# A change to a kernel

A Trainium2 kernel in Tile for eight cores. Each change is traced through the code before it is run; then its result is given, and at the end why.

## The inputs

From the reference program:

~~~python
kernel_name = 'mk_decoder_postln_d1_seqx_r4_5dc5e0'
~~~

The reference program's inputs, by name, type and shape, before any split over the cores:

~~~text
x: bfloat16 [4, 512, 256]
ctx_512: bfloat16 [4, 512, 128]
L0_attn_emb_weight: bfloat16 [32, 16]
L0_attn_qkv_w: bfloat16 [3072, 256]
L0_attn_o_w: bfloat16 [256, 1024]
L0_xattn_Wk: bfloat16 [256, 256]
L0_xattn_bk: bfloat16 [256]
L0_xattn_Wq: bfloat16 [256, 256]
L0_xattn_bq: bfloat16 [256]
L0_xattn_Wv: bfloat16 [256, 256]
L0_xattn_bv: bfloat16 [256]
L0_xattn_Wck: bfloat16 [128, 256]
L0_xattn_bck: bfloat16 [256]
L0_xattn_Wcq: bfloat16 [256, 256]
L0_xattn_bcq: bfloat16 [256]
L0_xattn_Wcv: bfloat16 [128, 256]
L0_xattn_bcv: bfloat16 [256]
L0_xattn_Wp: bfloat16 [256, 256]
L0_xattn_bp: bfloat16 [256]
L0_ffn_W1: bfloat16 [256, 64]
L0_ffn_b1: bfloat16 [64]
L0_ffn_W2: bfloat16 [64, 8]
L0_ffn_b2: bfloat16 [8]
L0_ffn_Wa: bfloat16 [8, 256, 1024]
L0_ffn_Wb: bfloat16 [8, 1024, 256]
~~~

## The kernel

This version passes the check below.

~~~python
import numpy as np
from concourse import mybir, bass
from concourse.masks import make_identity
from concourse.replica_groups import get_hbm_peer
FP = mybir.dt.float32
BF = mybir.dt.bfloat16
U32 = mybir.dt.uint32
AF = mybir.ActivationFunctionType
ALU = mybir.AluOpType
AX = mybir.AxisListType
EPS = 1e-5
FIRST = [0, 1, 2, 3, 4, 5, 6, 7, 8, 12, 16, 23, 32, 46, 64, 91]
def input_shard_spec():
    return {}
def bucket_onehot():
    oh = np.zeros((32, 768), np.float32)
    for u in range(768):
        rel = 511 - u
        d = sum(1 for f in FIRST if f <= abs(rel)) - 1
        oh[(16 if rel > 0 else 0) + d, u] = 1.0
    import ml_dtypes
    return oh.astype(ml_dtypes.bfloat16).view(np.uint16).view(np.float32)
def kernel(tc, ins, outs):
    nc = tc.nc
    out = outs[0]
    W = {k[3:] if k.startswith("L0_") else k: v for k, v in ins.items()}
    PE, DVE, ACT, POOL, SP = nc.tensor, nc.vector, nc.scalar, nc.gpsimd, nc.sync
    with tc.sbuf_pool(name="c", bufs=1) as cp, tc.sbuf_pool(name="w", bufs=4) as wp, tc.sbuf_pool(name="P", bufs=6) as pP, \
            tc.psum_pool(name="pS", bufs=2) as pS, tc.psum_pool(name="pO", bufs=2) as pO, \
            tc.psum_pool(name="pM", bufs=2) as pM, tc.manual_schedule():
        def T(shape, dt, name, tag=None):
            return cp.tile(shape, dt, name=name, tag=tag or name)
        def psM(shape, dt=FP):
            return pM.tile(shape, dt, name="m", tag="m")
        ohp = T([32, 384], FP, "ohp")
        oh_dram = nc.inline_tensor(bucket_onehot(), name="oh_dram")
        POOL.dma_start(out=ohp[:], in_=oh_dram[:, :])
        ohb = ohp[:].bitcast(BF)
        emb16 = T([32, 16], BF, "emb16")
        POOL.dma_start(out=emb16[:], in_=W["attn_emb_weight"][:, :])
        spid = SP.partition_id()
        b, hf = spid // 2, spid % 2
        apid = ACT.partition_id()
        ahf = apid % 2
        wnat = []
        for sec in range(3):
            t = T([128, 4, 256], BF, f"wnat{sec}")
            ACT.dma_start(out=t[:], in_=W["attn_qkv_w"][bass.ds(ahf * 512 + sec * 1024, 512)].rearrange("(t p) f -> p t f", p=128))
            wnat.append(t)
        xsb = T([128, 4, 256], BF, "xsb")
        SP.dma_start(out=xsb[:], in_=W["x"][bass.ds(b, 1)].rearrange("o (t p) f -> p (o t) f", p=128))
        ohb = ohp[:].bitcast(BF)
        junk = T([128, 512], BF, "junk")
        DVE.memset(junk[:], 0.0)
        dpid = DVE.partition_id()
        dhf = dpid % 2
        emb = T([32, 8], BF, "emb")
        DVE.tensor_copy(emb[:], emb16[:, bass.ds(dhf * 8, 8)])
        jp = psM([128, 512])
        def warm(n):
            for _ in range(n):
                PE.matmul(jp[:], junk[:, 0:128], junk[:], start=True, stop=True)
        warm(8)
        ident = T([128, 128], BF, "ident")
        make_identity(nc, ident[:])
        dcol = T([32, 128], BF, "dcol")
        POOL.tensor_tensor(dcol[:], ohb[:, 0:1].broadcast_to([32, 128]), ohb[:, 767:768].broadcast_to([32, 128]), ALU.subtract)
        V1 = T([128, 4, 8, 65], BF, "V1")
        POOL.memset(V1[:, :, :, 64:65], 1.0)
        ones_r = T([1, 512], BF, "ones_r")
        POOL.memset(ones_r[:], 1.0)
        ident2 = T([128, 128], BF, "ident2")
        ones_f = T([1, 128], FP, "ones_f")
        mcol = T([128, 1], BF, "mcol")
        epsc = T([128, 2], FP, "epsc")
        mhalf = T([128, 2], FP, "mhalf")
        tri = T([128, 128], BF, "tri")
        def late_consts():
            POOL.memset(epsc[:], EPS)
            POOL.memset(mhalf[:], -0.5)
            POOL.memset(mcol[:], 1.0 / 512)
            POOL.memset(ones_f[:], 1.0)
            POOL.memset(tri[:], 1.0)
            POOL.affine_select(out=tri[:], in_=tri[:], pattern=[[1, 128]], compare_op=ALU.is_ge, fill=0.0, base=0, channel_multiplier=-1)
            POOL.tensor_scalar(ident2[:], ident[:], 2.0, None, ALU.mult)
        xT = T([128, 2, 512], BF, "xT")
        def evac(eng, dst, src):
            if eng is ACT:
                ACT.copy(dst, src)
            else:
                DVE.tensor_copy(dst, src)
        def transposes(blocks):
            pt = psM([128, len(blocks) * 128], BF)
            for i, blk in enumerate(blocks):
                PE.transpose(pt[:, 128 * i:128 * i + 128], blk, ident[:])
            return pt
        def transpose_into(dst, blocks, eng):
            pt = transposes(blocks)
            evac(eng, dst, pt[:])
        wT = [T([128, 2, 512], BF, f"wT{sec}") for sec in range(3)]
        def wtrans(sec, eng):
            transpose_into(wT[sec][:].rearrange("p a b -> p (a b)"), [wnat[sec][:, i, c * 128:c * 128 + 128] for c in range(2) for i in range(4)], eng)
        QT = [T([128, 512], BF, f"QT{p}") for p in range(4)]
        KT = [T([128, 512], BF, f"KT{p}") for p in range(4)]
        def proj_one(dst, w, p, eng):
            pt = psM([128, 512])
            for c in range(2):
                PE.matmul(pt[:], w[:, c, p * 128:p * 128 + 128], xT[:, c, :], start=c == 0, stop=c == 1)
            evac(eng, dst[:], pt[:])
        def proj_q(p, eng=DVE):
            proj_one(QT[p], wT[0], p, eng)
        def proj_k(p, eng=DVE):
            proj_one(KT[p], wT[1], p, eng)
        def proj_v(t, eng=DVE):
            pt = psM([128, 512])
            for c in range(2):
                PE.matmul(pt[:], xT[:, c, t * 128:t * 128 + 128], wT[2][:, c, :], start=c == 0, stop=c == 1)
            evac(eng, V1[:, t, :, 0:64], pt[:].rearrange("p (h d) -> p h d", d=64))
        st = pS.tile([128, 2, 512], FP, name="S", tag="S")
        for i in range(2):
            PE.matmul(st[0:8, i, 0:384], emb[:], ohb[:, 384 * i:384 * i + 384], start=True, stop=True)
        PE.matmul(st[:, 0, 384:392], dcol[:], emb[:], start=True, stop=True)
        nfar = T([8, 1], FP, "nfar")
        DVE.tensor_scalar(nfar[:], st[0:8, 1, 383:384], -1.0, None, ALU.mult)
        tbl = T([8, 2, 384], BF, "tbl")
        ACT.activation(tbl[:], st[0:8, :, 0:384], AF.Exp, bias=nfar[:])
        cfar = T([128, 2, 8], FP, "cfar")
        for i in range(2):
            ACT.activation(cfar[:, i, :], st[:, 0, 384:392], AF.Exp, scale=1.0 - 2 * i)
        E = T([128, 8, 640], BF, "E")
        tflat = tbl[:].rearrange("p a b -> p (a b)")
        for h in range(8):
            sl = tflat[h:h + 1, 127:767]
            SP.dma_start(out=E[:, h, :], in_=bass.AP(sl.tensor, sl.offset, [list(sl.ap[0]), [-1, 128], [1, 640]]))
        transpose_into(xT[:].rearrange("p a b -> p (a b)"), [xsb[:, t, c * 128:c * 128 + 128] for c in range(2) for t in range(4)], DVE)
        warm(2)
        wtrans(0, DVE)
        warm(1)
        proj_q(0, ACT)
        wtrans(1, DVE)
        warm(2)
        proj_k(0, DVE)
        wtrans(2, ACT)
        V1c = T([128, 2, 8, 65], BF, "V1c")
        E2 = T([128, 8, 96], BF, "E2")
        def far_right(p):
            for h in (2 * p, 2 * p + 1):
                POOL.tensor_scalar(V1c[:, :, h, :], V1[:, 2:4, h, :], cfar[:, 0, h:h + 1], None, ALU.mult)
                POOL.tensor_scalar(E2[:, h, :], E[:, h, 288:384], cfar[:, 1, h:h + 1], None, ALU.mult)
        ctxn = T([128, 4, 128], BF, "ctxn")
        SP.dma_start(out=ctxn[:], in_=W["ctx_512"][bass.ds(b, 1)].rearrange("o (t p) f -> p (o t) f", p=128))
        xw = {}
        for n in ("Wck", "Wcv"):
            xw[n] = T([128, 1, 144], BF, n)
            POOL.memset(xw[n][:, :, 128:144], 0.0)
            SP.dma_start(out=xw[n][:, 0, 0:128], in_=W["xattn_" + n][:, bass.ds(hf * 128, 128)])
        for n in ("Wq", "Wk", "Wv", "Wcq"):
            xw[n] = T([128, 2, 144], BF, n)
            POOL.memset(xw[n][:, :, 128:144], 0.0)
            SP.dma_start(out=xw[n][:, :, 0:128], in_=W["xattn_" + n][:, bass.ds(hf * 128, 128)].rearrange("(t p) f -> p t f", p=128))
        brow = T([1, 4, 144], BF, "brow")
        POOL.memset(brow[:, :, 128:144], 0.0)
        for i, n in enumerate(("bq", "bk", "bcq", "bck")):
            SP.dma_start(out=brow[0:1, i, 0:128], in_=W["xattn_" + n][bass.ds(hf * 128, 128)].rearrange("(o f) -> o f", o=1))
        bvr = T([1, 2, 256], BF, "bvr")
        for i, n in enumerate(("bv", "bcv")):
            SP.dma_start(out=bvr[0:1, i, :], in_=W["xattn_" + n][:].rearrange("(o f) -> o f", o=1))
        ow = T([128, 2, 2, 512], BF, "ow")
        for i in range(2):
            half = hf if i == 0 else 1 - hf
            SP.dma_start(out=ow[:, i, :, :], in_=W["attn_o_w"][:, bass.ds(half * 512, 512)].rearrange("(t p) f -> p t f", p=128))
        wpn = T([128, 2, 256], BF, "wpn")
        SP.dma_start(out=wpn[:], in_=W["xattn_Wp"][:, :].rearrange("(t p) f -> p t f", p=128))
        wpj = T([128, 2, 256], BF, "wpj")
        for i in range(2):
            half = hf if i == 0 else 1 - hf
            SP.dma_start(out=wpj[:, i, :], in_=W["xattn_Wp"][bass.ds(half * 128, 128)])
        bp = T([1, 256], BF, "bp")
        SP.dma_start(out=bp[:], in_=W["xattn_bp"][:].rearrange("(o f) -> o f", o=1))
        w1b = T([128, 2, 64], BF, "w1b")
        SP.dma_start(out=w1b[:], in_=W["ffn_W1"][:, :].rearrange("(t p) f -> p t f", p=128))
        w2b = T([64, 8], BF, "w2b")
        SP.dma_start(out=w2b[:], in_=W["ffn_W2"][:, :])
        b12 = T([1, 72], BF, "b12")
        SP.dma_start(out=b12[:, 0:64], in_=W["ffn_b1"][:].rearrange("(o f) -> o f", o=1))
        SP.dma_start(out=b12[:, 64:72], in_=W["ffn_b2"][:].rearrange("(o f) -> o f", o=1))
        def slots(ap, h):
            return bass.AP(ap.tensor, ap.offset, [list(ap.ap[0]), [16, h], [1, 32]])
        xp = {n: T([128, xw[n].shape[1], 8, 32], BF, n + "p") for n in ("Wck", "Wcq", "Wk", "Wq")}
        bpd = T([1, 4, 8, 32], BF, "bpd")
        w1f = T([128, 2, 64], FP, "w1f")
        w2f = T([64, 8], FP, "w2f")
        b12f = T([1, 72], FP, "b12f")
        def pad_bias():
            for i in range(4):
                POOL.tensor_copy(bpd[:, i], slots(brow[0:1, i, :], 8))
        def pad_w(n):
            for c in range(xw[n].shape[1]):
                POOL.tensor_copy(xp[n][:, c], slots(xw[n][:, c, :], 8))
        def pad_weights():
            POOL.tensor_copy(w1f[:], w1b[:])
            POOL.tensor_copy(w2f[:], w2b[:])
            POOL.tensor_copy(b12f[:], b12[:])
        wa = T([128, 8, 2, 1024], BF, "wa")
        wb = T([128, 8, 8, 256], BF, "wb")
        pieces = []
        for z in range(8):
            for c in range(2):
                pieces.append((wa[:, z, c], W["ffn_Wa"][z, 128 * c:128 * c + 128]))
            for c in range(2):
                pieces.append((wb[:, z, 4 * c:4 * c + 4], W["ffn_Wb"][z, 512 * c:512 * c + 512].rearrange("(t p) f -> p t f", p=128)))
        sync_dep = mybir.DependencyInfo(mybir.DependencyClass.Sync, mybir.DependencyReason.DATA)
        def load_piece(after):
            if pieces:
                d, src = pieces.pop(0)
                i = SP.dma_start(out=d, in_=src)
                tc.add_manual_dep(i.ins, after.ins.name, sync_dep, reason="pace")
        rec = T([128, 96], FP, "rec")
        aT = [[[T([128, 2, 256], BF, f"aT{o}{q}{g}") for g in range(2)] for q in range(2)] for o in range(2)]
        yT = [[T([128, 256], BF, f"yT{o}{q}") for q in range(2)] for o in range(2)]
        omine = T([128, 2, 256], BF, "omine")
        oall = T([128, 8, 2, 256], BF, "oall")
        okm = T([128, 2], BF, "okm")
        okall = T([128, 8, 2], BF, "okall")
        shared = [t[:] for q in range(2) for t in aT[1][q]] + [t[:] for t in yT[1]] + [oall[:], okall[:]]
        x1 = T([128, 4, 256], BF, "x1", "wnat0")
        x1T = T([128, 2, 512], BF, "x1T", "wnat1")
        x2 = T([128, 4, 256], BF, "x2")
        x2T = T([128, 2, 512], BF, "x2T", "wnat2")
        owT = T([128, 8, 256], BF, "owT")
        with tc.collective(replica_groups=[list(range(8))], shared_outs=shared, sems=8) as cc:
            def psend(dst, src, sem):
                for arm in tc.SwitchCoreId([mybir.EngineType.Pool], n=128):
                    info = get_hbm_peer(arm.pa)
                    cc.remote_dma(dst, src, remote_sem=sem, pid=info.peer_pid, routing_id=info.peer_routing_id, dma_engine_mask=info.peer_dma_mask)
                cc.wait_inc(sem, 16, acquire=[dst])
            class Tile1:
                def __init__(self, qh, p, j):
                    self.qh, self.p, self.j = qh, p, j
                    self.plain = p == 0
                def S(self):
                    qh, p, j = self.qh, self.p, self.j
                    self.s = pS.tile([128, 2, 512], FP, name="S", tag="S")
                    for s in range(2):
                        kt = 2 * j + 1 - s
                        for i in range(2):
                            PE.matmul(self.s[:, i, 256 * s:256 * s + 256], KT[p][64 * i:64 * i + 64, kt * 128:kt * 128 + 128],
                                      QT[p][64 * i:64 * i + 64, qh * 256:qh * 256 + 256], start=True, stop=True)
                def X(self):
                    self.P = pP.tile([128, 2, 512], BF, name="P", tag="P")
                    return ACT.activation(self.P[:], self.s[:], AF.Exp, scale=0.125)
                def M(self):
                    qh, p, j, P = self.qh, self.p, self.j, self.P
                    c0 = qh * 256 - 128 * (2 * j + 1) + 384
                    if qh == 1 and j == 0:
                        v = P[:, :, 0:96]
                        DVE.tensor_tensor(v, v, E[:, 2 * p:2 * p + 2, c0:c0 + 96], ALU.mult)
                    elif qh == 0 and j == 1 and not self.plain:
                        v = P[:, :, 416:512]
                        DVE.tensor_tensor(v, v, E2[:, 2 * p:2 * p + 2, :], ALU.mult)
                    else:
                        e = E[:, 2 * p:2 * p + 2, c0:c0 + 256]
                        e = bass.AP(e.tensor, e.offset, [list(e.ap[0]), list(e.ap[1]), [128, 2], [1, 256]])
                        v = P[:].rearrange("p i (s f) -> p i s f", s=2)
                        DVE.tensor_tensor(v, v, e, ALU.mult)
                def PV(self):
                    qh, p, j, P = self.qh, self.p, self.j, self.P
                    if j == 0:
                        po_l1[0] = pO.tile([128, 2, 2, 65], FP, name="O", tag="O")
                    po = po_l1[0]
                    for s in range(2):
                        kt = 2 * j + 1 - s
                        v = V1c[:, kt - 2] if qh == 0 and j == 1 and not self.plain else V1[:, kt]
                        for i in range(2):
                            for qt in range(2):
                                PE.matmul(po[:, qt, i, :], P[:, i, 256 * s + 128 * qt:256 * s + 128 * qt + 128], v[:, 2 * p + i, :],
                                          start=(j == 0 and s == 0 and i == 0 and qt == 0), stop=(j == 1 and s == 1 and i == 1 and qt == 1), skip_group_check=True)
                def end0(self):
                    if self.j == 0:
                        return
                    po = po_l1[0]
                    o = (self.qh * 4 + self.p) * 4
                    rv = rec[:, o:o + 4].rearrange("p (t i) -> p t i", t=2)
                    DVE.reciprocal(rv, po[:, :, :, 64])
                    self.a = wp.tile([128, 2, 2, 64], BF, name="a", tag="a")
                    DVE.tensor_tensor(self.a[:], po[:, :, :, 0:64], rv.unsqueeze(3).broadcast_to([128, 2, 2, 64]), ALU.mult)
                def end1(self):
                    if self.j == 0:
                        return
                    qh, p = self.qh, self.p
                    pt = transposes([self.a[:, t].rearrange("p i d -> p (i d)") for t in range(2)])
                    DVE.tensor_copy(aT[0][qh][p // 2][:, p % 2, :], pt[:])
                    if p % 2:
                        g = p // 2
                        psend(aT[1][qh][g][:], aT[0][qh][g][:], cc.sems[qh * 2 + g])
            po_l1 = [None]
            def ln_a(po):
                stt = wp.tile([128, 2, 6], FP, name="bs", tag="bs")
                mv = wp.tile([128, 2, 2], FP, name="mv", tag="mv")
                rs = wp.tile([128, 2], FP, name="rs", tag="rs")
                for t in range(2):
                    DVE.bn_stats(stt[:, t, :], po[:, t, :])
                for t in range(2):
                    DVE.bn_aggr(mv[:, t, :], stt[:, t, :])
                POOL.tensor_tensor(rs[:], mv[:, :, 1], epsc[:], ALU.add)
                POOL.tensor_tensor(rs[:], rs[:], mhalf[:], ALU.pow)
                return po, mv, rs
            def ln_b(st, dst):
                po, mv, rs = st
                for t in range(2):
                    DVE.tensor_scalar(dst[:, t, :], po[:, t, :], mv[:, t, 0:1], rs[:, t:t + 1], ALU.subtract, ALU.mult)
            def to_T(src, dst, qh):
                pt = transposes([src[:, 2 * qh + t, c * 128:c * 128 + 128] for c in range(2) for t in range(2)])
                DVE.tensor_copy(dst[:, :, qh * 256:qh * 256 + 256], pt[:].rearrange("p (c t) -> p c t", c=2))
            held = {}
            def l1_out_a(qh):
                po = psM([128, 2, 256])
                for t in range(2):
                    PE.matmul(po[:, t, :], ident[:], xsb[:, 2 * qh + t, :], start=t == 0, stop=False, skip_group_check=True)
                for o in range(2):
                    for f in range(4):
                        for t in range(2):
                            PE.matmul(po[:, t, :], aT[o][qh][f // 2][:, f % 2, t * 128:t * 128 + 128], owT[:, o * 4 + f, :],
                                      start=False, stop=(o == 1 and f == 3 and t == 1), skip_group_check=True)
                held[1, qh] = ln_a(po)
            def l1_out_b(qh):
                ln_b(held[1, qh], x1[:, 2 * qh:2 * qh + 2, :])
            def owt(half, eng=DVE):
                transpose_into(owT[:, 4 * half:4 * half + 4, :].rearrange("p a b -> p (a b)"),
                               [ow[:, half, c, i * 128:i * 128 + 128] for i in range(4) for c in range(2)], eng)
            ctxT = T([128, 512], BF, "ctxT")
            QT2 = [T([128, 2, 256], BF, f"QT2{q}") for q in range(2)]
            KT2 = [T([128, 2, 256], BF, f"KT2{q}") for q in range(2)]
            QC2 = [T([128, 2, 256], BF, f"QC2{q}") for q in range(2)]
            KC2 = T([128, 2, 512], BF, "KC2")
            V2 = T([128, 4, 8, 17], BF, "V2")
            VC2 = T([128, 4, 8, 17], BF, "VC2")
            POOL.memset(V2[:, :, :, 16:17], 1.0)
            POOL.memset(VC2[:, :, :, 16:17], 1.0)
            bcol = T([128, 8], FP, "bcol")
            crow = T([1, 256], BF, "crow")
            def ctx_t():
                transpose_into(ctxT[:], [ctxn[:, t, :] for t in range(4)], DVE)
            bvc = T([128, 2], BF, "bvc")
            def ctx_bias():
                pt = psM([128, 512])
                for i, n in enumerate(("Wq", "Wk", "Wcq", "Wck")):
                    for g in range(2):
                        PE.matmul(pt[:, 2 * i + g:2 * i + g + 1], bpd[0:1, i, 4 * g:4 * g + 4, :].rearrange("p h d -> p (h d)"), ones_r[:, 0:1], start=True, stop=True)
                for c in range(2):
                    for i in range(2):
                        PE.matmul(pt[:, 8 + c:9 + c], bvr[0:1, i, 128 * c:128 * c + 128], ones_r[:, 0:1], start=i == 0, stop=i == 1)
                DVE.tensor_copy(bcol[:], pt[:, 0:8])
                DVE.tensor_copy(bvc[:], pt[:, 8:10])
            def ctx_crow():
                pc = psM([128, 512])
                for c in range(2):
                    PE.matmul(pc[0:1, 0:256], bvc[:, c:c + 1], wpn[:, c, :], start=c == 0, stop=False)
                PE.matmul(pc[0:1, 0:256], ones_r[:, 0:1], bp[:], start=False, stop=True)
                DVE.tensor_copy(crow[:], pc[0:1, 0:256])
            def ctx_k(g):
                pt = psM([128, 512])
                PE.matmul(pt[:], xp["Wck"][:, 0, 4 * g:4 * g + 4, :].rearrange("p h d -> p (h d)"), ctxT[:], start=True, stop=True)
                DVE.tensor_scalar(KC2[:, g, :], pt[:], bcol[:, 6 + g:7 + g], None, ALU.add)
            def ctx_v():
                pt = psM([128, 4, 128])
                for t in range(4):
                    PE.matmul(pt[:, t, :], ctxT[:, t * 128:t * 128 + 128], xw["Wcv"][:, 0, 0:128], start=True, stop=True)
                DVE.tensor_copy(VC2[:, :, :, 0:16], pt[:].rearrange("p t (h d) -> p t h d", d=16))
            def proj2(qh, n):
                q0 = qh * 256
                bi, dst = {"Wcq": (2, QC2), "Wq": (0, QT2), "Wk": (1, KT2)}[n]
                pt = psM([128, 2, 256])
                for g in range(2):
                    for c in range(2):
                        PE.matmul(pt[:, g, :], xp[n][:, c, 4 * g:4 * g + 4, :].rearrange("p h d -> p (h d)"), x1T[:, c, q0:q0 + 256], start=c == 0, stop=c == 1)
                for g in range(2):
                    DVE.tensor_scalar(dst[qh][:, g, :], pt[:, g, :], bcol[:, 2 * bi + g:2 * bi + g + 1], None, ALU.add)
            def proj2_v(qh):
                q0 = qh * 256
                pt = psM([128, 2, 128])
                for t in range(2):
                    for c in range(2):
                        PE.matmul(pt[:, t, :], x1T[:, c, q0 + t * 128:q0 + t * 128 + 128], xw["Wv"][:, c, 0:128], start=c == 0, stop=c == 1)
                DVE.tensor_copy(V2[:, 2 * qh:2 * qh + 2, :, 0:16], pt[:].rearrange("p t (h d) -> p t h d", d=16))
            po_l2 = [None]
            ysb = [wp.tile([128, 2, 2, 4, 16], BF, name="ysb", tag="ysb") for _ in range(2)]
            class Tile2:
                def __init__(self, qh, g, hp, kind, blocks, masked, first, last):
                    self.qh, self.g, self.hp, self.kind, self.blocks, self.masked, self.first, self.last = qh, g, hp, kind, blocks, masked, first, last
                def S(self):
                    qh, g = self.qh, self.g
                    self.s = pS.tile([128, 2, 512], FP, name="S", tag="S")
                    PE.matmul(self.s[:, 0, 0:384], junk[:, 0:128], junk[:, 0:384], start=True, stop=True)
                    for (kt, ql, qu, c0) in self.blocks:
                        for i in range(2):
                            hs = (2 * self.hp + i) * 32
                            if self.kind == "s":
                                lh = KT2[kt // 2][hs:hs + 16, g, (kt % 2) * 128:(kt % 2) * 128 + 128]
                                rh = QT2[qh][hs:hs + 16, g, ql:qu]
                            else:
                                lh = KC2[hs:hs + 16, g, kt * 128:kt * 128 + 128]
                                rh = QC2[qh][hs:hs + 16, g, ql:qu]
                            PE.matmul(self.s[:, i, c0:c0 + qu - ql], lh, rh, start=True, stop=True)
                def X(self):
                    b = self.blocks[-1]
                    n = b[3] + b[2] - b[1]
                    self.P = pP.tile([128, 2, 512], BF, name="P", tag="P")
                    return ACT.activation(self.P[:, :, 0:n], self.s[:, :, 0:n], AF.Exp, scale=0.25)
                def M(self):
                    if self.masked:
                        v = self.P[:].rearrange("p i (s f) -> p i s f", s=2)[:, :, :, 0:128]
                        DVE.tensor_tensor(v, v, tri[:].unsqueeze(1).unsqueeze(1).broadcast_to([128, 2, 2, 128]), ALU.mult)
                def PV(self):
                    if self.first:
                        po_l2[0] = pO.tile([128, 2, 4, 2, 17], FP, name="O", tag="O")
                    po = po_l2[0]
                    n = 0
                    last_kt = self.blocks[-1][0]
                    for (kt, ql, qu, c0) in self.blocks:
                        for i in range(2):
                            h = 4 * self.g + 2 * self.hp + i
                            for qt in range(ql // 128, qu // 128):
                                c = c0 + qt * 128 - ql
                                PE.matmul(po[:, qt, 2 * self.hp + i, 0 if self.kind == "s" else 1, :], self.P[:, i, c:c + 128],
                                          (V2 if self.kind == "s" else VC2)[:, kt, h, :], start=self.first and n == 0,
                                          stop=self.last and kt == last_kt and i == 1, skip_group_check=True)
                                n += 1
                def end0(self):
                    if not self.last:
                        return
                    po = po_l2[0]
                    o = 32 + (self.qh * 2 + self.g) * 16
                    rv = rec[:, o:o + 16].rearrange("p (a b c) -> p a b c", a=2, b=4)
                    DVE.reciprocal(rv, po[:, :, :, :, 16])
                    yy = wp.tile([128, 2, 4, 2, 16], BF, name="yy", tag="yy")
                    DVE.tensor_tensor(yy[:], po[:, :, :, :, 0:16], rv.unsqueeze(4).broadcast_to([128, 2, 4, 2, 16]), ALU.mult)
                    DVE.tensor_tensor(ysb[self.qh][:, :, self.g], yy[:, :, :, 0], yy[:, :, :, 1], ALU.add)
                def end1(self):
                    if not self.last or self.g == 0:
                        return
                    qh = self.qh
                    pt = transposes([ysb[qh][:, t].rearrange("p g h d -> p (g h d)") for t in range(2)])
                    DVE.tensor_copy(yT[0][qh][:], pt[:])
                    psend(yT[1][qh][:], yT[0][qh][:], cc.sems[4 + qh])
            def l2_out_a(qh):
                po = psM([128, 2, 256])
                for t in range(2):
                    PE.matmul(po[:, t, :], ident[:], x1[:, 2 * qh + t, :], start=t == 0, stop=False, skip_group_check=True)
                    PE.matmul(po[:, t, :], ones_r[:, 0:128], crow[:], start=False, stop=False, skip_group_check=True)
                for o in range(2):
                    for t in range(2):
                        PE.matmul(po[:, t, :], yT[o][qh][:, t * 128:t * 128 + 128], wpj[:, o, :], start=False, stop=(o == 1 and t == 1), skip_group_check=True)
                held[2, qh] = ln_a(po)
            def l2_out_b(qh):
                ln_b(held[2, qh], x2[:, 2 * qh:2 * qh + 2, :])
            tiles = [Tile1(qh, p, j) for qh in range(2) for p in range(4) for j in range(2)]
            for qh in range(2):
                for g in range(2):
                    kinds = [("c", [(0, 0, 256, 0), (1, 0, 256, 256)], False), ("c", [(2, 0, 256, 0), (3, 0, 256, 256)], False)]
                    if qh == 1:
                        kinds.append(("s", [(0, 0, 256, 0), (1, 0, 256, 256)], False))
                    kinds.append(("s", [(2 * qh, 0, 256, 0), (2 * qh + 1, 128, 256, 256)], True))
                    for hp in range(2):
                        for n, (kind, blocks, masked) in enumerate(kinds):
                            tiles.append(Tile2(qh, g, hp, kind, blocks, masked, hp == 0 and n == 0, hp == 1 and n == len(kinds) - 1))
            N = len(tiles)
            fill = {n: [] for n in range(N + 4)}
            def at(n, f, *a):
                fill[n].append(lambda: f(*a))
            at(0, proj_q, 1, DVE)
            at(0, proj_k, 1, DVE)
            at(0, proj_v, 0, ACT)
            at(0, proj_v, 1, DVE)
            at(1, proj_v, 2, ACT)
            at(1, proj_v, 3, DVE)
            at(1, lambda: [far_right(p) for p in range(1, 4)])
            at(2, proj_q, 2, ACT)
            at(2, proj_k, 2, DVE)
            at(2, pad_bias)
            at(6, pad_w, "Wck")
            at(6, pad_w, "Wcq")
            at(8, pad_w, "Wk")
            at(8, pad_w, "Wq")
            at(20, pad_weights)
            at(4, proj_q, 3, DVE)
            at(4, proj_k, 3, DVE)
            at(6, owt, 0, DVE)
            at(7, owt, 1, DVE)
            at(9, ctx_bias)
            at(9, ctx_t)
            at(10, ctx_k, 0)
            at(10, l1_out_a, 0)
            at(11, l1_out_b, 0)
            at(12, to_T, x1, x1T, 0)
            at(12, proj2, 0, "Wcq")
            at(13, ctx_v)
            at(13, proj2, 0, "Wk")
            at(14, proj2, 0, "Wq")
            at(14, proj2_v, 0)
            at(15, ctx_k, 1)
            at(16, ctx_crow)
            at(20, l1_out_a, 1)
            at(21, l1_out_b, 1)
            at(22, to_T, x1, x1T, 1)
            at(23, proj2, 1, "Wcq")
            at(24, proj2, 1, "Wk")
            at(25, proj2, 1, "Wq")
            at(26, proj2_v, 1)
            at(33, l2_out_a, 0)
            at(34, l2_out_b, 0)
            at(35, to_T, x2, x2T, 0)
            late_consts()
            tiles[0].S()
            for n in range(N + 3):
                if n + 1 < N:
                    tiles[n + 1].S()
                if n < N:
                    x = tiles[n].X()
                    if n >= 3:
                        load_piece(x)
                if 1 <= n <= N:
                    tiles[n - 1].PV()
                    tiles[n - 1].end0()
                if n < N:
                    tiles[n].M()
                if 2 <= n <= N + 1:
                    tiles[n - 2].end1()
                for f in fill[n]:
                    f()
            l2_out_a(1)
            l2_out_b(1)
            to_T(x2, x2T, 1)
            ok1 = T([128, 96], FP, "ok1")
            ok2 = T([128, 96], FP, "ok2")
            POOL.tensor_scalar(ok1[:], rec[:], 1e-30, None, ALU.is_ge)
            POOL.tensor_scalar(ok2[:], rec[:], 1e30, None, ALU.is_le)
            POOL.tensor_tensor(ok1[:], ok1[:], ok2[:], ALU.mult)
            okr = T([128, 1], FP, "okr")
            DVE.tensor_reduce(okr[:], ok1[:], axis=AX.X, op=ALU.min)
            DVE.tensor_copy(okm[:], okr[:].broadcast_to([128, 2]))
            cc.remote_dma_broadcast_einops(okall[:], okm[:], remote_sem=cc.sems[6], repeat="R p f -> S p R f")
            cc.wait_inc(cc.sems[6], 16, acquire=[okall[:]])
            x2o = T([128, 2, 256], BF, "x2o")
            x2To = T([128, 2, 256], BF, "x2To")
            DVE.tensor_copy(x2To[:], x2T[:, :, bass.ds(dhf * 256, 256)])
            DVE.tensor_copy(x2o[:], x2[:, bass.ds(dhf * 2, 2), :])
            pr = psM([128, 512])
            for c in range(2):
                for t in range(4):
                    PE.matmul(pr[:, c:c + 1], x2[:, t, c * 128:c * 128 + 128], mcol[:], start=t == 0, stop=t == 3)
            pool_T = T([128, 2], FP, "poolT")
            DVE.tensor_copy(pool_T[:], pr[:, 0:2])
            ph = psM([128, 512])
            for c in range(2):
                PE.matmul(ph[0:64, 0:1], w1f[:, c, :], pool_T[:, c:c + 1], start=c == 0, stop=False)
            PE.matmul(ph[0:64, 0:1], b12f[:, 0:64], ones_f[:, 0:1], start=False, stop=True)
            hb = T([64, 128], FP, "hb")
            ACT.activation(hb[:], ph[0:64, 0:1].broadcast_to([64, 128]), AF.Tanh)
            pl = psM([128, 512])
            PE.matmul(pl[:, 0:8], hb[:], w2f[:], start=True, stop=False)
            PE.matmul(pl[:, 0:8], ones_f[:], b12f[:, 64:72], start=False, stop=True)
            lg = T([128, 8], FP, "lg")
            DVE.tensor_copy(lg[:], pl[:, 0:8])
            top = T([128, 8], FP, "top")
            DVE.max(top[:], lg[:])
            tix = T([128, 8], U32, "tix")
            DVE.max_index(tix[:], top[:], lg[:])
            ntop = T([128, 1], FP, "ntop")
            DVE.tensor_scalar(ntop[:], top[:, 0:1], -1.0, None, ALU.mult)
            tw = T([128, 4], FP, "tw")
            ACT.activation(tw[:, 0:3], top[:, 0:3], AF.Exp, bias=ntop[:], accum_out=tw[:, 3:4])
            rw = T([128, 1], FP, "rw")
            DVE.reciprocal(rw[:], tw[:, 3:4])
            twn = T([128, 3], FP, "twn")
            DVE.tensor_scalar(twn[:], tw[:, 0:3], rw[:], None, ALU.mult)
            waz, wbz = [], []
            for z in range(3):
                r = DVE.value_load(tix[0:1, z:z + 1], min_val=0, max_val=7)
                ta = T([128, 2, 1024], BF, f"waz{z}", ("ow", "V1", "E")[z])
                DVE.tensor_copy(ta[:].rearrange("p c f -> p (c f)"), wa[:, bass.ds(r, 1)].rearrange("p o c f -> p (o c f)"))
                tb = T([128, 8, 256], BF, f"wbz{z}", ("owT", "wbz1", "wbz2")[z])
                DVE.tensor_scalar(tb[:].rearrange("p c f -> p (c f)"), wb[:, bass.ds(r, 1)].rearrange("p o c f -> p (o c f)"), twn[:, z:z + 1], None, ALU.mult)
                waz.append(ta)
                wbz.append(tb)
            acc = [pO.tile([128, 512], FP, name="O", tag="O") for _ in range(2)]
            for t in range(2):
                PE.matmul(acc[t][:, 0:256], ident2[:], x2o[:, t, :], start=True, stop=False)
            for z in range(3):
                for fh in range(2):
                    S = pS.tile([128, 2, 512], FP, name="S", tag="S")
                    for k in range(4):
                        f = fh * 4 + k
                        for c in range(2):
                            PE.matmul(S[:, k // 2, (k % 2) * 256:(k % 2) * 256 + 256], waz[z][:, c, f * 128:f * 128 + 128], x2To[:, c, :], start=c == 0, stop=c == 1)
                    hT = pP.tile([128, 4, 256], BF, name="P", tag="P")
                    ACT.activation(hT[:].rearrange("p a b -> p (a b)"), S[:].rearrange("p a b -> p (a b)"), AF.Gelu_apprx_tanh)
                    for k in range(4):
                        f = fh * 4 + k
                        for t in range(2):
                            PE.matmul(acc[t][:, 0:256], hT[:, k, t * 128:t * 128 + 128], wbz[z][:, f, :], start=False, stop=(z == 2 and f == 7))
            for t in range(2):
                stt = wp.tile([128, 6], FP, name="bs", tag="bs")
                mv = wp.tile([128, 2], FP, name="mv", tag="mv")
                rs = wp.tile([128, 1], FP, name="rs", tag="rs")
                DVE.bn_stats(stt[:], acc[t][:, 0:256])
                DVE.bn_aggr(mv[:], stt[:])
                POOL.tensor_tensor(rs[:], mv[:, 1:2], epsc[:, 0:1], ALU.add)
                POOL.tensor_tensor(rs[:], rs[:], mhalf[:, 0:1], ALU.pow)
                DVE.tensor_scalar(omine[:, t, :], acc[t][:, 0:256], mv[:, 0:1], rs[:], ALU.subtract, ALU.mult)
            cc.remote_dma_broadcast_einops(oall[:], omine[:], remote_sem=cc.sems[7], repeat="R p t f -> S p R t f")
            cc.wait_inc(cc.sems[7], 16, acquire=[oall[:]])
        SP.dma_start(out=out[:, :, :].rearrange("b (h t p) f -> p (b h) t f", h=2, p=128), in_=oall[:])
~~~

## The check

Each version is built for the chip and then run in the instruction-level simulator with its race detector on. The run must end, and the outputs must be finite and agree with the reference within bounds. A version can fail by a data race, a semaphore race, a deadlock, NaN or inf, wrong values, a read of memory that it has not written, or a refusal by the build. The simulator fills memory that was never written with NaN and refuses most reads of bytes that still belong to an earlier tile. Tile gives a tile its slot at its first write; tiles of one tag take their slots in the order in which the code first writes them, while other ready work may be reordered; a deadlock over slots is found when the kernel is built.

## Change 1, to the kernel above

~~~diff
--- before.py
+++ after.py
@@ -56,7 +56,7 @@
         dhf = dpid % 2
         emb = T([32, 8], BF, "emb")
         DVE.tensor_copy(emb[:], emb16[:, bass.ds(dhf * 8, 8)])
-        jp = psM([128, 512])
+        jp = pO.tile([128, 512], FP, name="O", tag="O")
         def warm(n):
             for _ in range(n):
                 PE.matmul(jp[:], junk[:, 0:128], junk[:], start=True, stop=True)
@@ -89,17 +89,19 @@
                 ACT.copy(dst, src)
             else:
                 DVE.tensor_copy(dst, src)
-        def transposes(blocks):
-            pt = psM([128, len(blocks) * 128], BF)
+        def transposes(blocks, ps=psM):
+            pt = ps([128, len(blocks) * 128], BF)
             for i, blk in enumerate(blocks):
                 PE.transpose(pt[:, 128 * i:128 * i + 128], blk, ident[:])
             return pt
-        def transpose_into(dst, blocks, eng):
-            pt = transposes(blocks)
+        def psO(shape, dt=FP):
+            return pO.tile(shape, dt, name="O", tag="O")
+        def transpose_into(dst, blocks, eng, ps=psM):
+            pt = transposes(blocks, ps)
             evac(eng, dst, pt[:])
         wT = [T([128, 2, 512], BF, f"wT{sec}") for sec in range(3)]
-        def wtrans(sec, eng):
-            transpose_into(wT[sec][:].rearrange("p a b -> p (a b)"), [wnat[sec][:, i, c * 128:c * 128 + 128] for c in range(2) for i in range(4)], eng)
+        def wtrans(sec, eng, ps=psM):
+            transpose_into(wT[sec][:].rearrange("p a b -> p (a b)"), [wnat[sec][:, i, c * 128:c * 128 + 128] for c in range(2) for i in range(4)], eng, ps)
         QT = [T([128, 512], BF, f"QT{p}") for p in range(4)]
         KT = [T([128, 512], BF, f"KT{p}") for p in range(4)]
         def proj_one(dst, w, p, eng):
@@ -136,11 +138,11 @@
         warm(2)
         wtrans(0, DVE)
         warm(1)
-        proj_q(0, ACT)
-        wtrans(1, DVE)
-        warm(2)
+        wtrans(1, ACT, psO)
+        warm(1)
+        proj_q(0, DVE)
         proj_k(0, DVE)
-        wtrans(2, ACT)
+        wtrans(2, ACT, psO)
         V1c = T([128, 2, 8, 65], BF, "V1c")
         E2 = T([128, 8, 96], BF, "E2")
         def far_right(p):
@@ -457,10 +459,10 @@
             tiles = [Tile1(qh, p, j) for qh in range(2) for p in range(4) for j in range(2)]
             for qh in range(2):
                 for g in range(2):
-                    kinds = [("c", [(0, 0, 256, 0), (1, 0, 256, 256)], False), ("c", [(2, 0, 256, 0), (3, 0, 256, 256)], False)]
+                    kinds = [("s", [(2 * qh, 0, 256, 0), (2 * qh + 1, 128, 256, 256)], True)]
                     if qh == 1:
                         kinds.append(("s", [(0, 0, 256, 0), (1, 0, 256, 256)], False))
-                    kinds.append(("s", [(2 * qh, 0, 256, 0), (2 * qh + 1, 128, 256, 256)], True))
+                    kinds += [("c", [(0, 0, 256, 0), (1, 0, 256, 256)], False), ("c", [(2, 0, 256, 0), (3, 0, 256, 256)], False)]
                     for hp in range(2):
                         for n, (kind, blocks, masked) in enumerate(kinds):
                             tiles.append(Tile2(qh, g, hp, kind, blocks, masked, hp == 0 and n == 0, hp == 1 and n == len(kinds) - 1))
@@ -474,32 +476,32 @@
             at(0, proj_v, 1, DVE)
             at(1, proj_v, 2, ACT)
             at(1, proj_v, 3, DVE)
-            at(1, lambda: [far_right(p) for p in range(1, 4)])
-            at(2, proj_q, 2, ACT)
+            at(2, lambda: [far_right(p) for p in range(1, 4)])
+            at(1, proj_q, 2, ACT)
             at(2, proj_k, 2, DVE)
-            at(2, pad_bias)
+            at(3, pad_bias)
+            at(3, proj_q, 3, ACT)
+            at(4, proj_k, 3, DVE)
             at(6, pad_w, "Wck")
             at(6, pad_w, "Wcq")
+            at(7, owt, 0, ACT)
+            at(8, owt, 1, DVE)
             at(8, pad_w, "Wk")
             at(8, pad_w, "Wq")
-            at(20, pad_weights)
-            at(4, proj_q, 3, DVE)
-            at(4, proj_k, 3, DVE)
-            at(6, owt, 0, DVE)
-            at(7, owt, 1, DVE)
             at(9, ctx_bias)
-            at(9, ctx_t)
-            at(10, ctx_k, 0)
-            at(10, l1_out_a, 0)
-            at(11, l1_out_b, 0)
+            at(10, ctx_t)
+            at(11, l1_out_a, 0)
+            at(12, l1_out_b, 0)
             at(12, to_T, x1, x1T, 0)
-            at(12, proj2, 0, "Wcq")
-            at(13, ctx_v)
             at(13, proj2, 0, "Wk")
-            at(14, proj2, 0, "Wq")
+            at(13, proj2, 0, "Wq")
             at(14, proj2_v, 0)
-            at(15, ctx_k, 1)
-            at(16, ctx_crow)
+            at(14, ctx_k, 0)
+            at(15, proj2, 0, "Wcq")
+            at(15, ctx_v)
+            at(17, ctx_k, 1)
+            at(18, ctx_crow)
+            at(19, pad_weights)
             at(20, l1_out_a, 1)
             at(21, l1_out_b, 1)
             at(22, to_T, x1, x1T, 1)
@@ -519,15 +521,15 @@
                     x = tiles[n].X()
                     if n >= 3:
                         load_piece(x)
+                if 2 <= n <= N + 1:
+                    tiles[n - 2].end1()
+                for f in fill[n]:
+                    f()
                 if 1 <= n <= N:
                     tiles[n - 1].PV()
                     tiles[n - 1].end0()
                 if n < N:
                     tiles[n].M()
-                if 2 <= n <= N + 1:
-                    tiles[n - 2].end1()
-                for f in fill[n]:
-                    f()
             l2_out_a(1)
             l2_out_b(1)
             to_T(x2, x2T, 1)
~~~

### Trace

1. Diff by hunk.
- `jp` moves from `psM` to `pO.tile(..., tag="O")`, one bank.
- `transposes`, `transpose_into` and `wtrans` gain `ps`; `psO` draws tag "O".
- Prologue: `wtrans(1, ACT, psO)`, `warm(1)`, `proj_q(0, DVE)`, `proj_k(0, DVE)`, `wtrans(2, ACT, psO)`.
- `kinds`: the masked "s" tile comes first and the two "c" tiles last; this touches `po_l2` start and stop flags.
- `fill` table: many entries shift; `owt(0)` and `proj_q(3)` are evacuated by ACT.
- Main loop: `end1(n-2)` and `fill[n]` now precede `PV(n-1)`, `end0(n-1)` and `M(n)`.

2. PSUM space. `pS` holds 2 slots of [128,2,512] fp32, 4 KiB each, so 4 banks; `pO` has 2 and `pM` 2. The total is 8. `jp` is 512×4 = 2048 B; a `psO` transpose tile is 8×128×2 = 2048 B. The last phase's `acc` is already a [128,512] FP tile of tag "O", so the slot size does not grow.

3. Do the "O" slots run out in the prologue? `jp` is first written in `warm(8)` and takes slot 0. The `wtrans(1)` tile takes slot 1. The following `warm(1)` writes `jp` for the last time. The `wtrans(2)` tile is the third: `jp`'s last accessor is an earlier PE matmul, so a slot frees without waiting on anything later. The fourth is `po` in `PV(0)` at n=1, and it needs the ACT copy of slot 1 or 0. Those ACT copies wait only on PE transposes already issued. No cycle forms, and no later `warm` call touches `jp`.

4. Names and operands. `psO` is defined before its first call. `ps([128, 1024], BF)` binds `dt` to BF, so the transposes keep their bf16 output. `ACT.copy` reads PSUM and writes SBUF, which the Trainium skill (PSUM) lists as legal for ScalarE. `owt(0, ACT)` copies [128,1024] into `owT[:, 0:4, :]`, 4×256 = 1024 columns.

5. Prologue data. `proj_q(0)` reads `wT[0]`, written by `wtrans(0, DVE)`, and `xT`. `proj_k(0)` reads `wT[1]`, now copied by ACT and emitted before it. `wT[2]` is first read by `proj_v(0)` in `fill[0]`, after `wtrans(2)`. All writers come earlier in the code, and Tile adds the waits.

6. First-layer trips.
- n=0: `S(1)`, `X(0)`, then `fill[0]` (QT[1], KT[1], V1 rows 0 and 1), then `M(0)`.
- n=1: `S(2)` reads QT[1] and KT[1], both ready. `fill[1]` writes V1 rows 2 and 3 and QT[2]. `PV(0)` reads V1[1], V1[0].
- n=2: `fill[2]` does `far_right` and KT[2]; `PV(1)` has p=0, so `plain` selects V1[3], V1[2], written at n=1.
- n=3: `S(4)` uses QT[2] and KT[2]. `M(3)` is qh=0, p=1, j=1 and reads `E2`. Does moving `far_right` to 2 leave it too late? It is emitted in n=2, before `M(3)`; `PV(3)` at n=4 then reads `V1c`. Both are covered.
- n=5: `S(6)` uses QT[3] from 3 and KT[3] from 4.

7. Could `end1` before `PV` read a missing `self.a`? `end1(n-2)` needs `end0(n-2)`, which ran in iteration n-1. `PV(n-1)` needs `M(n-1)`, also in iteration n-1. The global `po_l1[0]` is replaced only inside `PV` at j=0 and read by the `end0` of the j=1 tile right after its own `PV`; `end1` does not touch it.

8. First output projection. Tile 7 (qh=0, p=3, j=1) has `end1` at n=9, which copies `aT[0][0][1]` and sends. `l1_out_a(0)` is at 11, reading `aT[1][0]`, acquired by `cc.wait_inc(sem, 16, acquire=[dst])`, and `owT`, from 7 and 8. It now stands before `PV(10)` on PE. Can waiting on the peer there lock both cores? The peer's send depends on its own tiles up to 7, all emitted ahead of its n=11; neither side's send waits for the other's `l1_out_a`. That closes the cycle question. For qh=1, tile 15 ends at n=17 and `l1_out_a(1)` is at 20.

9. Held `pM` slots. The `po` of `l1_out_a(0)` stays live to `l1_out_b(0)` at 12. Between them come `PV(10)` and `end1(10)`; tile 10 has j=0 and returns. At 20–21 `end1(19)` is not last, and at 33–34 `end1(32)` returns early. No `psM` tile lies between any pair, so even one free slot is not needed.

10. Second-layer feed. Tiles: 16–21 and 22–27 for qh=0 (3 kinds × 2 hp × 2 g), 28–43 for qh=1, so N=44.
- Tile 16 is now "s"; `S(16)` is at n=15 and reads KT2[0] and QT2[0], written at 13, after `l1_out_b` and `to_T` at 12. Its `PV` at n=17 reads V2 from 14.
- Tile 17 is "c"; `S` at 16 reads KC2[:,0] from 14 and QC2[0] from 15; `PV` at 18 reads VC2 from 15.
- Tile 23 is the first "c" of g=1; `S` at 22 reads KC2[:,1] from 17.
- Tile 28 is masked "s" of qh=1; `S` at 27 reads KT2[1] (24) and QT2[1] (25); V2 rows 2, 3 come at 26, before `PV` at 29. QC2[1] is from 23.
- `ctx_bias` at 9 follows `pad_bias` at 3; `ctx_t` at 10 precedes `ctx_k` at 14. `crow` at 18 precedes `l2_out_a(0)` at 33.

11. Accumulation after the reorder. A start clears the bits of the whole 2 KiB bank on the written quadrants and a non-start write then overwrites where clear, as the Trainium skill (PSUM) states. The new first matmul is kt=2qh, i=0, qt=0 of hp=0. It clears the bank; each other (qt, head, kind) slice is overwritten at first touch. Block kt=2qh writes qt 0 and 1; block 2qh+1 adds qt=1 only. The "c" slices get kt 0–3. Does any slice stay unwritten before `DVE.reciprocal`? For each head both kinds write both qt, so none does. `start` is `self.first and n == 0`, once per group; stop moves to kt=3 of the last "c" tile.

12. Masked tile bounds. `X` width is 256+256−128 = 384; the mask touches columns 0:128 and 256:384, and `PV` reads up to 384. Columns 384:512 of P are unread.

13. End of loop. Tile 27's `end1` is at n=29, ahead of 33. Tile 43's `PV` is at n=44 and its `end1` at 45; the range runs to 46. `l2_out_a(1)` follows. `pad_weights` at 19 precedes `w1f`. `load_piece` still gets 41 calls for 32 pieces, and each semaphore is used once.

14. Weighing. No reader precedes its writer, no slot cycle appears, and the softmax sum is only reordered. The riskiest new access is `S(16)` at n=15 reading KT2[0] and QT2[0]; `at(13, proj2, 0, "Wk")` and `at(13, proj2, 0, "Wq")` close it. The forecast is a pass.

Verdict before the run: it passes the check (chance of passing: 90 in 100).

### Result

The version passed the check.

## Why change 1 passed

A near version read memory that it had not written, or went out of bounds:

~~~text
concourse.bass_interp.WorkerFailure: Worker process crashed during simulation: 1 (exit code 1), 2 (exit code 1), 3 (exit code 1), 4 (exit code 1), 5 (exit code 1), 6 (exit code 1), 7 (exit code 1), 8 (exit code 1)
Worker 1 raised RuntimeError: Attempt to read data for sbuf tensor KT2_172 (id: 34) accessed memory that's uninitialized
(The other workers' errors are in this exception's `raised`, and on stderr.)
~~~

From that version to this one:

~~~diff
--- before.py
+++ after.py
@@ -473,14 +473,14 @@
             at(0, proj_q, 1, DVE)
             at(0, proj_k, 1, DVE)
-            at(1, proj_v, 0, ACT)
-            at(1, proj_v, 1, DVE)
-            at(2, proj_v, 2, ACT)
-            at(2, proj_v, 3, DVE)
+            at(0, proj_v, 0, ACT)
+            at(0, proj_v, 1, DVE)
+            at(1, proj_v, 2, ACT)
+            at(1, proj_v, 3, DVE)
             at(2, lambda: [far_right(p) for p in range(1, 4)])
-            at(2, proj_q, 2, ACT)
-            at(3, proj_k, 2, DVE)
+            at(1, proj_q, 2, ACT)
+            at(2, proj_k, 2, DVE)
             at(3, pad_bias)
-            at(4, proj_q, 3, ACT)
-            at(5, proj_k, 3, DVE)
+            at(3, proj_q, 3, ACT)
+            at(4, proj_k, 3, DVE)
             at(6, pad_w, "Wck")
             at(6, pad_w, "Wcq")
~~~

`tiles[n + 1].S()` opens each trip, before `for f in fill[n]`. A projection needed by `S(n+1)` must therefore sit in `fill[n-1]` or earlier; that rule comes from the code.

`S(4)` (qh=0, p=2, j=0) is emitted at n=3 and reads `QT[2]` and `KT[2]`. Here `at(1, proj_q, 2, ACT)` and `at(2, proj_k, 2, DVE)` write both first. `S(6)` at n=5 reads `QT[3]` and `KT[3]`, written by `at(3, proj_q, 3, ACT)` and `at(4, proj_k, 3, DVE)`.

The near version had `at(3, proj_k, 2, DVE)`, so `S(4)` preceded its writer within the same trip. The message names `KT2_172`. The name `f"KT{p}"` gives `KT2` for p=2, while the second layer's tiles are `KT20` and `KT21`, and `S(4)` is the only read of `KT[2]` that the near code places ahead of its write; the message does not name the instruction. `at(5, proj_k, 3, DVE)` would have repeated the fault at `S(6)` (not run past the first error).

The near version's `proj_v` entries at 1 and 2 were still ahead of their readers: `PV(0)` at n=1 and `PV(1)` at n=2 follow the fill.

On a chip. No chip run of this version is shown, and a pass in the simulator leaves that open.

The trace in hindsight. Step 6 decided it: it ran the first trips and placed `KT[2]` at n=2 before `S(4)` at n=3, and `KT[3]` at 4 before `S(6)` at n=5. Step 14 named `S(16)` as the riskiest access; its writers at 13 do precede n=15, but the near run broke one layer earlier. The pass settles the "O" slot doubt of step 3, which the build decides, and, for the simulator, the peer wait doubt of step 8. No second fault was named.

To carry over. When fill work is rescheduled in a software-pipelined loop, compare each writer's slot with the trip that emits its first reader and with the order inside that trip: here a write in `fill[n]` comes too late for `S(n+1)`.
